# A change to a kernel

A Trainium2 kernel in raw Bass. Each change is traced through the code before it is run; then its result is given, and at the end why.

## The reference

~~~python
import numpy as np
import jax
import jax.numpy as jnp
def _softmax(x, axis=-1):
    return jax.nn.softmax(x, axis=axis)
def _gelu(x):
    return jax.nn.gelu(x, approximate=True)
def _silu(x):
    return jax.nn.silu(x)
def _sigmoid(x):
    return jax.nn.sigmoid(x)
def _layernorm(x, axis=-1, eps=1e-05):
    m = jnp.mean(x, axis=axis, keepdims=True)
    v = jnp.var(x, axis=axis, keepdims=True)
    return (x - m) / jnp.sqrt(v + eps)
def _scatter_add(tgt, idx, src, axis=0):
    return tgt.at[idx].add(src)
def _segment_sum(src, seg, n):
    return jax.ops.segment_sum(src, seg, n)
kernel_name = 'mk_adj_resnorm_d1_adj_r2_84101d'
def setup_inputs(seed: int=0):
    np.random.seed(seed)
    _w = jnp.asarray
    def _rec_inputs():
        import jax
        import jax.numpy as jnp
        _gk = jax.random.key(seed)
        x = -0.0005207 + 1.001 * jax.random.normal(jax.random.fold_in(_gk, 1), (4096, 128), jnp.float32)
        _a = jax.random.bernoulli(jax.random.fold_in(_gk, 2), 0.00195312, (4096, 4096))
        _a = jnp.logical_or(_a, jnp.swapaxes(_a, -1, -2))
        _a = jnp.logical_or(_a, jnp.eye(4096, dtype=bool))
        _af = _a.astype(jnp.float32)
        _af = _af * jax.random.uniform(jax.random.fold_in(_gk, 3), (4096, 4096), jnp.float32, 0.05, 5.41998)
        adj = _af
        return (x, adj)
    x, adj = _rec_inputs()
    def _L0_gnn_setup():
        import jax, jax.numpy as jnp
        import numpy as np
        N = 4096
        C = 128
        key = jax.random.key(seed)
        k1, k2, k3 = jax.random.split(key, 3)
        x = jax.random.normal(k1, (N, C), dtype=jnp.float32)
        evals = jax.random.uniform(k2, (N,), dtype=jnp.float32)
        evecs = jax.random.normal(k3, (N, N), dtype=jnp.float32)
        t = jnp.ones((1,), dtype=jnp.float32)
        return {'x': x, 'evals': evals, 'evecs': evecs, 't': t}
    _L0_gnn_all = _L0_gnn_setup()
    _L0_gnn_in = {k: v for k, v in _L0_gnn_all.items() if k in ('evals', 't')}
    del _L0_gnn_all
    return {'x': x, 'adj': adj, 'L0_gnn_evals': _L0_gnn_in['evals'], 'L0_gnn_t': _L0_gnn_in['t']}
def reference(x, adj, L0_gnn_evals, L0_gnn_t):
    import jax
    import jax.numpy as jnp
    def _L0_gnn_ref(x, evals, evecs, t):
        import jax, jax.numpy as jnp
        import numpy as np
        N = 4096
        C = 128
        t_eff = jnp.clip(t[0], 1e-08, None)
        x_spec = jnp.einsum('nk,nc->kc', evecs, x)
        coefs = jnp.exp(-evals * t_eff)[:, None]
        out = jnp.einsum('nk,kc->nc', evecs, coefs * x_spec)
        return out
    x = _layernorm(x + _L0_gnn_ref(x, L0_gnn_evals, adj, L0_gnn_t), axis=-1)
    return x
_drawn_inputs = setup_inputs
def setup_inputs(seed=0):
    import zlib
    import numpy as np
    out = dict(_drawn_inputs(seed))
    spreads = {}
    factors = {}
    for name, (base, spread) in spreads.items():
        noise = np.random.default_rng([zlib.crc32(name.encode()), seed]).standard_normal(out[name].shape)
        drawn = base * np.exp(spread * noise) if base else spread * noise
        out[name] = jnp.asarray(drawn.astype(out[name].dtype))
    for name, factor in factors.items():
        out[name] = (out[name] * factor).astype(out[name].dtype)
    return out
~~~

## The kernel

This version passes the check below. Lines that stand in the diff are not repeated here, as marked.

~~~python
from contextlib import ExitStack
import concourse.bass as bass
from concourse import mybir
F32 = mybir.dt.float32
F32R = mybir.dt.float32r
ACT = mybir.ActivationFunctionType
ALU = mybir.AluOpType
P = 128
SQ = 32
N = 4096
C = 128
KB = 512
JT = KB // P
PAIR = 2 * P
GROUP = 2 * PAIR
BLOCKS = N // KB
# ... lines 17 to 25 stand in the diff
        def sb(name, shape, dt=F32):
            return ctx.enter_context(nc.sbuf_tensor(name, shape, dt))
        def pb(name, shape):
            return ctx.enter_context(nc.psum_tensor(name, shape, F32))
        def sem(name):
            return ctx.enter_context(nc.semaphore(name))
        raw = sb("raw", [P, RAW, 2 * KB])
        a_hi = sb("a_hi", [P, 2, 2 * KB], F32R)
        a_lo = sb("a_lo", [P, 2, 2 * KB], F32R)
        x_hi = sb("x_hi", [P, N // P * C], F32R)
        x_lo = sb("x_lo", [P, N // P * C], F32R)
        at_hi = sb("at_hi", [P, JT, QUARTERS * GROUP], F32R)
        at_lo = sb("at_lo", [P, JT, QUARTERS * GROUP], F32R)
        b_raw = sb("b_raw", [P, 2, 2 * KB])
# ... lines 40 to 45 stand in the diff
        y_lo = sb("y_lo", [P, JT, C], F32R)
        outT = sb("outT", [P, N])
        ident = sb("ident", [P, P])
        coef = sb("coef", [P, N // P])
        t_col = sb("t_col", [P, 1])
        neg_t = sb("neg_t", [P, 1])
        stat6 = sb("stat6", [P, 4, 6])
        mean_var = sb("mean_var", [P, 2, 4, 2])
        var_eps = sb("var_eps", [P, 2, 4])
        std = sb("std", [P, 2, 4])
        rstd = sb("rstd", [P, 2, 4])
        shift = sb("shift", [P, 2, 4])
        ps_spec = pb("ps_spec", [P, KB])
        ps_y = pb("ps_y", [P, JT, C])
        ps_t = pb("ps_t", [P, 2, JT, PAIR])
        ps_out = pb("ps_out", [P, 2, GROUP])
        identity_zeroed = sem("identity_zeroed")
        identity_ready = sem("identity_ready")
        evals_loaded = sem("evals_loaded")
        t_loaded = sem("t_loaded")
# ... lines 66 to 72 stand in the diff
        hi_ready = sem("hi_ready")
        lo_v_ready = sem("lo_v_ready")
        lo_g_ready = sem("lo_g_ready")
        spec_done = sem("spec_done")
        turned = [sem(f"turned{k}") for k in range(2)]
# ... lines 78 to 86 stand in the diff
        y_hi_ready = sem("y_hi_ready")
        y_ready = sem("y_ready")
# ... lines 89 to 95 stand in the diff
        std_ready = sem("std_ready")
# ... lines 97 to 103 stand in the diff
        out_groups = out.rearrange("(g m p) c -> g p m c", m=GROUP // P, p=P)
        XQ = N // QUARTERS // P * C
        x_stage = [b_raw[:, 0], b_raw[:, 1],
                   b_sq[:, 0].rearrange("p j n -> p (j n)"), b_sq[:, 1].rearrange("p j n -> p (j n)")]
        def k_tiles(cols):
# ... lines 109 to 116 stand in the diff
                if unroll:
                    for q in range(QUARTERS - 1):
                        quarter(b, q, first, last, False)
                else:
                    with eng.Fori(0, QUARTERS - 1) as q:
                        quarter(b, q, first, last, False)
                quarter(b, QUARTERS - 1, first, last, True)
            one(0, True, False)
            with eng.Fori(1, BLOCKS - 1) as b:
                one(b, False, False)
            one(BLOCKS - 1, False, True)
        block = ctx.enter_context(nc.Block())
        @block.sync
        def _(sp):
            def load_pair(i, b, q):
# ... lines 132 to 143 stand in the diff
                        sp.wait_ge(b_turned, u * 2 + (i - 9))
                        load_strips(i, u // QUARTERS - 1, u % QUARTERS)
                    sp.wait_ge(lo_v_ready, u * 4 + (i - 3))
                    sp.wait_ge(lo_g_ready, u * 4 + (i - 3))
                    if i < 2:
                        sp.wait_ge(turned[i], u)
                    load_pair(i, u // QUARTERS, u % QUARTERS)
            def load_x(n):
                sp.dma_start(x_stage[n].rearrange("p (m c) -> p m c", c=C), x_quarters[n])\
                    .then_inc(x_loaded[n], 16)
            for i in range(RAW):
                load_pair(i, 0, 0)
                if i == 0:
                    load_x(0)
            load_x(1)
            load_quarter(1, strips=False)
            load_x(2)
# ... lines 161 to 167 stand in the diff
                if i < 2:
                    sp.wait_ge(turned[i], QUARTERS)
                sp.wait_ge(lo_v_ready, 4 * QUARTERS + i - 3)
                sp.wait_ge(lo_g_ready, 4 * QUARTERS + i - 3)
                load_pair(i, 1, 0)
# ... lines 173 to 204 stand in the diff
            def split_strips(b, q, k):
                act.wait_ge(b_turned, b * 8 + q * 2 + (k - 7))
                if k == 0:
                    act.wait_ge(group_added, b * GROUPS + q * 2)
                nc.scalar.activation(bt_hi[:, :, k * PAIR:(k + 1) * PAIR], b_sq[:, k], ACT.Copy)\
                    .then_inc(bt_hi_ready, 1)
# ... lines 211 to 218 stand in the diff
                    if i >= 2:
                        act.wait_ge(turned[i - 2], b * QUARTERS + q + 1)
                        if i == 2 and not first:
                            act.wait_ge(group_done, (b - 1) * GROUPS + q * 2 + 1)
                        nc.scalar.activation(at_hi[:, :, bass.ds(q * GROUP + (i - 2) * PAIR, PAIR)],
                                             ps_t[:, i - 2], ACT.Copy).then_inc(at_hi_ready, 1)
                    if end and i == 3:
                        act.wait_ge(spec_done, b * 16 + 16)
# ... lines 227 to 271 stand in the diff
                quarter(0, q, True, False, q == QUARTERS - 1)
            with pool.Fori(1, BLOCKS - 1) as b:
                with pool.Fori(0, QUARTERS) as q:
# ... lines 275 to 303 stand in the diff
                scale = coef[:, bass.ds((b - 1) * JT, JT)].unsqueeze(2).to_broadcast([P, JT, C])
                nc.vector.tensor_tensor(y_full, ps_y[:], scale, ALU.mult).then_inc(y_full_ready, 1)
            def split_y(b):
                dve.wait_ge(y_full_ready, b)
                nc.vector.tensor_copy(y_hi[:], y_full).then_inc(y_hi_ready, 1)
                dve.wait_ge(y_hi_ready, b)
                nc.vector.tensor_tensor(y_lo[:], y_full, y_hi[:].bitcast(F32), ALU.subtract).then_inc(y_ready, 1)
            def add_group(b, g, bank):
                dve.wait_ge(group_done, (b - 1) * GROUPS + g + 1)
                dve.wait_ge(group_added, b * GROUPS + g - (GROUPS - 1))
                sums = outT[:, bass.ds(g * GROUP, GROUP)]
                nc.vector.tensor_tensor(sums, sums, ps_out[:, bank], ALU.add).then_inc(group_added, 1)
            def turn_strips(b, q, k, begins=False):
# ... lines 317 to 324 stand in the diff
            def begin(b, first):
                if not first:
                    split_y(b)
# ... lines 328 to 340 stand in the diff
                        dve.wait_ge(at_hi_ready, b * 8 + q * 2 + (i - 1))
                        cols = bass.ds(q * GROUP + (i - 2) * PAIR, PAIR)
                        nc.vector.tensor_tensor(at_lo[:, :, cols], ps_t[:, i - 2], at_hi[:, :, cols].bitcast(F32),
                                                ALU.subtract).then_inc(at_lo_ready, 1)
                    if end and i == 3:
                        turn_strips(b, q + 1, 1, begins=first)
                        if not first:
                            add_group(b, q * 2 + 1, 1)
                        make_y(b + 1)
                        if not last:
                            low_ahead(i)
                        continue
                    if not (last and end and i >= 2):
                        low_ahead(i)
                    if first and i == 1 and not end:
                        round_x(q + 1)
                    if i >= 2 and not (first and not end):
                        turn_strips(b, q + 1, i - 2, begins=first)
                    if i == 3 and not first:
                        add_group(b, q * 2 + 1, 1)
            for q in range(QUARTERS):
                quarter(0, q, True, False, q == QUARTERS - 1)
            with dve.Fori(1, BLOCKS - 1) as b:
                begin(b, False)
                with dve.Fori(0, QUARTERS - 1) as q:
                    quarter(b, q, False, False, False)
                quarter(b, QUARTERS - 1, False, False, True)
            begin(BLOCKS - 1, False)
            with dve.Fori(0, QUARTERS - 1) as q:
# ... lines 370 to 383 stand in the diff
                for m in range(4):
                    s = nc.vector.bn_aggr(mean_var[:, g % 2, m, :], stat6[:, m, :])
                s.then_inc(mean_ready, 1)
            def row_var_eps(g):
                dve.wait_ge(mean_ready, g + 1)
                nc.vector.tensor_scalar_add(var_eps[:, g % 2], mean_var[:, g % 2, :, 1], EPS).then_inc(var_ready, 1)
            def row_rstd(g):
                dve.wait_ge(std_ready, g + 1)
                if g >= 2:
                    dve.wait_ge(normed, g - 1)
                nc.vector.reciprocal(rstd[:, g % 2], std[:, g % 2]).then_inc(rstd_ready, 1)
            def row_shift(g):
                dve.wait_ge(rstd_ready, g + 1)
# ... lines 397 to 419 stand in the diff
        def _(pe):
            pe.wait_ge(identity_ready, 1)
            def turn_pair(i):
                for n in range(2):
                    tile = k_tiles(raw[:, i, n * KB:(n + 1) * KB])
                    for j in range(JT):
                        last = nc.tensor.transpose(ps_t[:, i, j, n * P:(n + 1) * P], tile[:, j], ident[:])
                last.then_inc(turned[i], 1)
            def spectrum(b, q, i):
                count = b * 16 + q * 4 + (i + 1)
                if isinstance(b, int) and b == 0:
# ... lines 431 to 467 stand in the diff
            def turn_spectrum(b):
                pe.wait_ge(xspec_ready, b)
# ... lines 470 to 475 stand in the diff
            def begin(b, first):
                if not first:
                    turn_spectrum(b)
# ... lines 479 to 484 stand in the diff
                    if i >= 2 and not (last and end):
                        pe.wait_ge(raw_loaded[i - 2], (b * QUARTERS + q + 2) * 16)
                        pe.wait_ge(at_lo_ready, b * 8 + q * 2 + (i - 1))
# ... lines 488 to 506 stand in the diff
    import numpy as np
    import concourse.bacc as bacc
    from concourse.bass_utils import run_bass_kernel_spmd
    nc = bacc.Bacc("TRN2", target_bir_lowering=False, num_devices=1)
    arrays, args = {}, []
    for name in _INS:
        a = np.ascontiguousarray(inputs[name])
        arrays[f"in_{name}"] = a
        args.append(nc.dram_tensor(f"in_{name}", a.shape, mybir.dt.from_np(a.dtype), kind="ExternalInput").ap())
    result = nc.dram_tensor("out_0", (N, C), F32, kind="ExternalOutput").ap()
    build(nc, *args, result)
    return run_bass_kernel_spmd(nc, [arrays], core_ids=[0]).results[0]["out_0"]
~~~

## The check

Each version is built for the chip and then run in the instruction-level simulator with its race detector on. The run must end, and the outputs must be finite and agree with the reference within bounds. A version can fail by a data race, a semaphore race, a deadlock, NaN or inf, wrong values, a read of memory that it has not written, or a refusal by the build. The simulator fills memory that was never written with NaN and refuses most reads of bytes that still belong to an earlier tile. The race detector takes semaphore waits and drains, with what follows from them, as order. Queue order serves between TensorE's matmuls and transposes, except in the row-tile case below; on another engine it does not order a compute instruction's write after an earlier compute instruction's read, whatever the distance. It also counts as data races, when nothing orders them, two engines on one PSUM bank and 32-partition quadrant, reads included; two matmuls from different row tiles of one tiling mode into one bank and quadrant; and two Pool instructions in which different Q7 cores both read or both write the same 16 partitions, the cores being counted from each operand's start partition. A wait on an engine's compute instruction covers its earlier compute instructions. Most reads of SBUF or PSUM bytes last written under another tensor's name are refused, padding included.

## Change 1, to the kernel above

~~~diff
--- before.py
+++ after.py
@@ -17,9 +17,12 @@
 GROUPS = N // GROUP
 QUARTERS = GROUPS // 2
 RAW = 4
+ROW_SLOTS = 4
 V_COLS = 448
 EPS = 1e-5
 T_MIN = 1e-8
+ODD_AT = [2, 4, 6, 7]
+LAST_ORDER = [0, 2, 1, 4, 3, 6, 5, 7]
 def build(nc, x, adj, evals, t, out):
     ctx = ExitStack()
     with ctx:
@@ -40,6 +43,8 @@
         b_sq = sb("b_sq", [P, 2, JT, PAIR])
         bt_hi = sb("bt_hi", [P, JT, GROUP], F32R)
         bt_lo = sb("bt_lo", [P, JT, GROUP], F32R)
+        bt_hi_pairs = bt_hi[:].rearrange("p (i j) n -> p i (j n)", i=2)
+        bt_lo_pairs = bt_lo[:].rearrange("p (i j) n -> p i (j n)", i=2)
         xspec = sb("xspec", [P, KB])
         y_full = xspec[:].rearrange("p (j c) -> p j c", c=C)
         y_hi = sb("y_hi", [P, JT, C], F32R)
@@ -66,7 +71,7 @@
         neg_t_ready = sem("neg_t_ready")
         coef_ready = sem("coef_ready")
         x_loaded = [sem(f"x_loaded{n}") for n in range(QUARTERS)]
-        x_back = [sem(f"x_back{n}") for n in range(QUARTERS)]
+        x_turned = sem("x_turned")
         x_hi_ready = sem("x_hi_ready")
         x_lo_ready = sem("x_lo_ready")
         raw_loaded = [sem(f"raw_loaded{i}") for i in range(RAW)]
@@ -78,9 +83,10 @@
         at_hi_ready = sem("at_hi_ready")
         at_lo_ready = sem("at_lo_ready")
         b_loaded = [sem(f"b_loaded{k}") for k in range(2)]
+        c_loaded = [sem(f"c_loaded{k}") for k in range(2)]
         b_turned = sem("b_turned")
         bt_hi_ready = sem("bt_hi_ready")
-        bt_lo_ready = sem("bt_lo_ready")
+        bt_lo_ready = [sem(f"bt_lo_ready{k}") for k in range(2)]
         xspec_ready = sem("xspec_ready")
         xspec_turned = sem("xspec_turned")
         y_full_ready = sem("y_full_ready")
@@ -89,7 +95,6 @@
         group_done = sem("group_done")
         group_added = sem("group_added")
         rows_turned = sem("rows_turned")
-        rows_ready = sem("rows_ready")
         stats_ready = sem("stats_ready")
         mean_ready = sem("mean_ready")
         var_ready = sem("var_ready")
@@ -97,7 +102,7 @@
         rstd_ready = sem("rstd_ready")
         norm_ready = sem("norm_ready")
         normed = sem("normed")
-        stored = sem("stored")
+        stored = [sem(f"stored{n}") for n in range(ROW_SLOTS)]
         adj_pairs = adj.rearrange("(r t p) k -> r p t k", t=2, p=P)
         adj_strips = adj.rearrange("(r s n) k -> r n s k", s=PAIR // SQ, n=SQ)
         x_quarters = x.rearrange("(g m p) c -> g p m c", g=QUARTERS, p=P)
@@ -109,8 +114,19 @@
             return cols.rearrange("p (k j) -> p j k", j=JT)
         def final_bank(g):
             return ps_t[:, (g // 2) % 2, 2 * (g % 2):2 * (g % 2) + 2, :].rearrange("p j n -> p (j n)")
-        def rows(g):
-            return raw[:, g // 2, (g % 2) * GROUP:(g % 2 + 1) * GROUP]
+        def rows(s):
+            return raw[:, 2 + s // 2 % 2, (s % 2) * GROUP:(s % 2 + 1) * GROUP]
+        def a_slot(i, first):
+            i = i % 4 if first else i % 2
+            if i < 2:
+                return a_hi[:, i], a_lo[:, i]
+            return bt_hi_pairs[:, i - 2], bt_lo_pairs[:, i - 2]
+        def strips_slot(o, k):
+            return (raw if o % 2 else b_raw)[:, k]
+        def odd_parts(o):
+            if o % 2 == 0:
+                return bt_hi[:], bt_lo[:]
+            return tuple(m[:].rearrange("p i (j n) -> p (i j) n", n=GROUP) for m in (a_hi, a_lo))
         def over_blocks(eng, begin, quarter, unroll=False):
             def one(b, first, last):
                 begin(b, first)
@@ -132,12 +148,13 @@
                 sp.dma_start(raw[:, i].rearrange("p (t k) -> p t k", t=2),
                              adj_pairs[bass.ds(q * 4 + i, 1), :, :, bass.ds(b * KB, KB)]
                              .rearrange("r p t k -> p (r t) k")).then_inc(raw_loaded[i], 16)
-            def load_strips(k, b, q):
+            def load_strips(k, b, q, slot=None, loaded=b_loaded):
+                slot = b_raw[:, k] if slot is None else slot
                 strips = adj_strips[bass.ds(q * 4 + 2 + k, 1), :, :, bass.ds(b * KB, KB)]
                 for a in range(P // SQ):
                     src = strips[:, :, :, a * P:(a + 1) * P]
-                    sp.dma_start(b_raw[a * SQ:(a + 1) * SQ, k].rearrange("n (s c) -> n s c", c=P),
-                                 src.rearrange("r n s c -> n (r s) c")).then_inc(b_loaded[k], 16)
+                    sp.dma_start(slot[a * SQ:(a + 1) * SQ].rearrange("n (s c) -> n s c", c=P),
+                                 src.rearrange("r n s c -> n (r s) c")).then_inc(loaded[k], 16)
             def load_quarter(u, strips=True):
                 for i in range(RAW):
                     if i < 2 and strips:
@@ -161,7 +178,8 @@
             load_x(3)
             load_quarter(2, strips=False)
             load_quarter(3, strips=False)
-            sp.wait_ge(x_lo_ready, 2)
+            sp.wait_ge(x_lo_ready, QUARTERS // 2)
+            sp.wait_ge(x_turned, GROUPS // 2)
             for k in range(2):
                 load_strips(k, 0, 0)
             for i in range(RAW):
@@ -173,32 +191,32 @@
             with sp.Fori(QUARTERS + 1, BLOCKS * QUARTERS) as u:
                 load_quarter(u)
             last = BLOCKS * QUARTERS
-            for u in range(last, last + QUARTERS):
+            for o in range(QUARTERS):
                 for k in range(2):
-                    sp.wait_ge(b_turned, u * 2 + (k - 9))
-                    load_strips(k, BLOCKS - 1, u % QUARTERS)
-                if u == last:
-                    for n in range(QUARTERS):
-                        if n < 2:
-                            sp.wait_ge(turned[n], u)
-                        sp.wait_ge(lo_v_ready, u * 4 + (n - 3))
-                        sp.wait_ge(lo_g_ready, u * 4 + (n - 3))
-                        sp.dma_start(raw[:, n].rearrange("p (m c) -> p m c", c=C), x_quarters[n])\
-                            .then_inc(x_back[n], 16)
-            for g in range(GROUPS):
-                sp.wait_ge(normed, g + 1)
-                sp.dma_start(out_groups[g], rows(g).rearrange("p (m c) -> p m c", c=C)).then_inc(stored, 16)
-            sp.wait_ge(stored, 16 * GROUPS)
+                    if o == 1:
+                        sp.wait_ge(lo_v_ready, last * 4 + (k - 3))
+                        sp.wait_ge(lo_g_ready, last * 4 + (k - 3))
+                        sp.wait_ge(turned[k], last)
+                    else:
+                        before = last + o - (1 if o == 0 else 2)
+                        sp.wait_ge(b_turned, (before - QUARTERS) * 2 + k + 1)
+                    load_strips(k, BLOCKS - 1, o, strips_slot(o, k), c_loaded if o % 2 else b_loaded)
+            for s in range(GROUPS):
+                sp.wait_ge(normed, s + 1)
+                sp.dma_start(out_groups[LAST_ORDER[s]], rows(s).rearrange("p (m c) -> p m c", c=C))\
+                    .then_inc(stored[s % ROW_SLOTS], 16)
+            for n in range(ROW_SLOTS):
+                sp.wait_ge(stored[n], 16 * GROUPS // ROW_SLOTS)
         @block.scalar
         def _(act):
             act.dma_start(coef[:].rearrange("p (b j) -> p b j", j=JT),
                           evals.rearrange("(b p j) -> p b j", p=P, j=JT)).then_inc(evals_loaded, 16)
             act.dma_start(t_col[:], t.rearrange("(a b) -> a b", a=1).to_broadcast([P, 1])).then_inc(t_loaded, 16)
-            def round_pair(i):
-                nc.scalar.activation(a_hi[:, i % 2], raw[:, i % RAW], ACT.Copy).then_inc(hi_ready, 1)
+            def round_pair(i, first):
+                nc.scalar.activation(a_slot(i, first)[0], raw[:, i % RAW], ACT.Copy).then_inc(hi_ready, 1)
             for i in range(2):
                 act.wait_ge(raw_loaded[i], 16)
-                round_pair(i)
+                round_pair(i, True)
             act.wait_ge(evals_loaded, 16)
             act.wait_ge(neg_t_ready, 1)
             nc.scalar.activation(coef[:], coef[:], ACT.Exp, scale=neg_t[:]).then_inc(coef_ready, 1)
@@ -211,8 +229,11 @@
             def quarter(b, q, first, last, end):
                 def round_ahead(i):
                     act.wait_ge(raw_loaded[(i + 2) % RAW], (b * QUARTERS + q + (i + 2) // RAW + 1) * 16)
-                    act.wait_ge(spec_done, b * 16 + q * 4 + (i + 1))
-                    round_pair(i + 2)
+                    if not first:
+                        act.wait_ge(spec_done, b * 16 + q * 4 + (i + 1))
+                    elif q * 4 + i >= 2:
+                        act.wait_ge(spec_done, q * 4 + i - 1)
+                    round_pair(i + 2, first)
                 for i in range(4):
                     if i < 2 and not first:
                         split_strips(b, q, i)
@@ -227,45 +248,70 @@
                         nc.scalar.activation(xspec[:], ps_spec[:], ACT.Copy).then_inc(xspec_ready, 1)
                     if not (last and end and i >= 2):
                         round_ahead(i)
-            over_blocks(act, lambda b, first: None, quarter)
-            for g in range(GROUPS + 2):
-                if g % 2 == 0 and g < GROUPS:
-                    for k in range(2):
-                        split_strips(BLOCKS, g // 2, k)
-                if g < 2:
-                    continue
-                n = g - 2
-                act.wait_ge(var_ready, n + 1)
-                nc.scalar.activation(std[:, n % 2], var_eps[:, n % 2], ACT.Sqrt).then_inc(std_ready, 1)
-                act.wait_ge(norm_ready, n + 1)
+                    if first and i < 2:
+                        g = 2 * q + i
+                        act.wait_ge(x_turned, g + 1)
+                        nc.scalar.activation(outT[:, g * GROUP:(g + 1) * GROUP], ps_out[:, i], ACT.Copy)\
+                            .then_inc(group_added, 1)
+            for q in range(QUARTERS):
+                quarter(0, q, True, False, q == QUARTERS - 1)
+            with act.Fori(1, BLOCKS - 1) as b:
+                with act.Fori(0, QUARTERS - 1) as q:
+                    quarter(b, q, False, False, False)
+                quarter(b, QUARTERS - 1, False, False, True)
+            with act.Fori(0, QUARTERS - 1) as q:
+                quarter(BLOCKS - 1, q, False, True, False)
+            quarter(BLOCKS - 1, QUARTERS - 1, False, True, True)
+            def odd_hi(o):
+                if o == 0:
+                    act.wait_ge(group_done, (BLOCKS - 1) * GROUPS)
+                elif o >= 2:
+                    act.wait_ge(group_done, (BLOCKS - 1) * GROUPS + ODD_AT[o - 2] + 1)
+                for k in range(2):
+                    act.wait_ge(b_turned, (BLOCKS - 1) * 8 + o * 2 + k + 1)
+                    nc.scalar.activation(odd_parts(o)[0][:, :, k * PAIR:(k + 1) * PAIR], b_sq[:, k], ACT.Copy)\
+                        .then_inc(bt_hi_ready, 1)
+            def normalise(s):
+                act.wait_ge(norm_ready, s + 1)
+                if s >= ROW_SLOTS:
+                    act.wait_ge(stored[s % ROW_SLOTS], 16 * (s // ROW_SLOTS))
                 for m in range(4):
-                    row = nc.scalar.activation(rows(n)[:, m * C:(m + 1) * C], rows(n)[:, m * C:(m + 1) * C],
-                                               ACT.Identity, bias=shift[:, n % 2, m:m + 1],
-                                               scale=rstd[:, n % 2, m:m + 1])
+                    row = nc.scalar.activation(rows(s)[:, m * C:(m + 1) * C], final_bank(s)[:, m * C:(m + 1) * C],
+                                               ACT.Identity, bias=shift[:, s % 2, m:m + 1],
+                                               scale=rstd[:, s % 2, m:m + 1])
                 row.then_inc(normed, 1)
+            odd_hi(0)
+            odd_hi(1)
+            for s in range(GROUPS):
+                act.wait_ge(var_ready, s + 1)
+                nc.scalar.activation(std[:, s % 2], var_eps[:, s % 2], ACT.Sqrt).then_inc(std_ready, 1)
+                normalise(s)
+                if s in (1, 3):
+                    odd_hi(2 + s // 2)
         @block.gpsimd
         def _(pool):
             nc.gpsimd.memset(ident[:], 0.0).then_inc(identity_zeroed, 1)
             pool.wait_ge(identity_zeroed, 1)
             nc.gpsimd.affine_select(out=ident[:], in_=ident[:], compare_op=ALU.not_equal, fill=1.0, base=0,
                                     pattern=[[-1, P]], channel_multiplier=1).then_inc(identity_ready, 1)
-            def low_part(i):
-                nc.gpsimd.tensor_tensor(a_lo[:, i % 2, V_COLS:], raw[:, i % RAW, V_COLS:],
-                                        a_hi[:, i % 2, V_COLS:].bitcast(F32), ALU.subtract).then_inc(lo_g_ready, 1)
+            def low_part(i, first):
+                hi, lo = a_slot(i, first)
+                nc.gpsimd.tensor_tensor(lo[:, V_COLS:], raw[:, i % RAW, V_COLS:], hi[:, V_COLS:].bitcast(F32),
+                                        ALU.subtract).then_inc(lo_g_ready, 1)
             def low_x(n):
                 pool.wait_ge(x_hi_ready, n + 1)
                 cols = slice(n * XQ, (n + 1) * XQ)
                 nc.gpsimd.tensor_tensor(x_lo[:, cols], x_stage[n], x_hi[:, cols].bitcast(F32), ALU.subtract)\
                     .then_inc(x_lo_ready, 1)
             pool.wait_ge(hi_ready, 1)
-            low_part(0)
+            low_part(0, True)
             low_x(0)
             pool.wait_ge(hi_ready, 2)
-            low_part(1)
+            low_part(1, True)
             def quarter(b, q, first, last, end):
                 for i in range(2 if last and end else 4):
                     pool.wait_ge(hi_ready, b * 16 + q * 4 + (i + 3))
-                    low_part(i + 2)
+                    low_part(i + 2, first)
                     if first and i == 1 and not end:
                         low_x(q + 1)
             for q in range(QUARTERS):
@@ -275,29 +321,27 @@
                     quarter(b, q, False, False, False)
             for q in range(QUARTERS):
                 quarter(BLOCKS - 1, q, False, True, q == QUARTERS - 1)
-            for q in range(QUARTERS):
-                for k in range(2):
-                    pool.wait_ge(bt_hi_ready, BLOCKS * 8 + q * 2 + (k - 7))
-                    cols = slice(k * PAIR, (k + 1) * PAIR)
-                    nc.gpsimd.tensor_tensor(bt_lo[:, :, cols], b_sq[:, k], bt_hi[:, :, cols].bitcast(F32),
-                                            ALU.subtract).then_inc(bt_lo_ready, 1)
+            for o in range(QUARTERS):
+                pool.wait_ge(bt_hi_ready, (BLOCKS - 1) * 8 + o * 2 + 1)
+                hi, lo = odd_parts(o)
+                nc.gpsimd.tensor_tensor(lo[:, :, :PAIR], b_sq[:, 0], hi[:, :, :PAIR].bitcast(F32),
+                                        ALU.subtract).then_inc(bt_lo_ready[0], 1)
         @block.vector
         def _(dve):
-            def low_part(i):
-                nc.vector.tensor_tensor(a_lo[:, i % 2, :V_COLS], raw[:, i % RAW, :V_COLS],
-                                        a_hi[:, i % 2, :V_COLS].bitcast(F32), ALU.subtract).then_inc(lo_v_ready, 1)
+            def low_part(i, first):
+                hi, lo = a_slot(i, first)
+                nc.vector.tensor_tensor(lo[:, :V_COLS], raw[:, i % RAW, :V_COLS], hi[:, :V_COLS].bitcast(F32),
+                                        ALU.subtract).then_inc(lo_v_ready, 1)
             def round_x(n):
                 dve.wait_ge(x_loaded[n], 16)
                 nc.vector.tensor_copy(x_hi[:, n * XQ:(n + 1) * XQ], x_stage[n]).then_inc(x_hi_ready, 1)
-            for g in range(GROUPS):
-                nc.vector.memset(outT[:, g * GROUP:(g + 1) * GROUP], 0.0).then_inc(group_added, 1)
             dve.wait_ge(t_loaded, 16)
             nc.vector.tensor_scalar(neg_t[:], t_col[:], T_MIN, -1.0, ALU.max, ALU.mult).then_inc(neg_t_ready, 1)
             round_x(0)
             dve.wait_ge(hi_ready, 1)
-            low_part(0)
+            low_part(0, True)
             dve.wait_ge(hi_ready, 2)
-            low_part(1)
+            low_part(1, True)
             dve.wait_ge(coef_ready, 1)
             def make_y(b):
                 dve.wait_ge(xspec_turned, b)
@@ -317,8 +361,9 @@
                 dve.wait_ge(b_loaded[k], (b * 4 + q - 3) * (16 * P // SQ))
                 if begins:
                     dve.wait_ge(x_lo_ready, QUARTERS)
+                    dve.wait_ge(x_turned, GROUPS)
                 else:
-                    dve.wait_ge(bt_lo_ready, b * 8 + q * 2 + (k - 9))
+                    dve.wait_ge(bt_lo_ready[k], b * 4 + q - 4)
                 nc.vector.transpose(b_sq[:, k].rearrange("p j (s n) -> p s j n", n=SQ),
                                     b_raw[:, k].rearrange("p (s n j) -> p s j n", j=JT, n=SQ))\
                     .then_inc(b_turned, 1)
@@ -328,13 +373,13 @@
             def quarter(b, q, first, last, end):
                 def low_ahead(i):
                     dve.wait_ge(hi_ready, b * 16 + q * 4 + (i + 3))
-                    low_part(i + 2)
+                    low_part(i + 2, first)
                 for i in range(4):
                     if i < 2 and not first:
                         dve.wait_ge(bt_hi_ready, b * 8 + q * 2 + (i - 7))
                         cols = slice(i * PAIR, (i + 1) * PAIR)
                         nc.vector.tensor_tensor(bt_lo[:, :, cols], b_sq[:, i], bt_hi[:, :, cols].bitcast(F32),
-                                                ALU.subtract).then_inc(bt_lo_ready, 1)
+                                                ALU.subtract).then_inc(bt_lo_ready[i], 1)
                     if i == 2 and not first:
                         add_group(b, q * 2, 0)
                     if i >= 2:
@@ -370,14 +415,31 @@
                 quarter(BLOCKS - 1, q, False, True, False)
             quarter(BLOCKS - 1, QUARTERS - 1, False, True, True)
             split_y(BLOCKS)
-            def add_residual(g):
+            def turn_odd(o):
+                for k in range(2):
+                    dve.wait_ge((c_loaded if o % 2 else b_loaded)[k],
+                                (o // 2 + 1 if o % 2 else (BLOCKS - 1) * 4 + o // 2 + 1) * (16 * P // SQ))
+                    dve.wait_ge(bt_lo_ready[k], (BLOCKS - 1) * 4 + o)
+                    nc.vector.transpose(b_sq[:, k].rearrange("p j (s n) -> p s j n", n=SQ),
+                                        strips_slot(o, k).rearrange("p (s n j) -> p s j n", j=JT, n=SQ))\
+                        .then_inc(b_turned, 1)
+            def odd_lo(o):
+                dve.wait_ge(bt_hi_ready, (BLOCKS - 1) * 8 + o * 2 + 2)
+                hi, lo = odd_parts(o)
+                nc.vector.tensor_tensor(lo[:, :, PAIR:], b_sq[:, 1], hi[:, :, PAIR:].bitcast(F32),
+                                        ALU.subtract).then_inc(bt_lo_ready[1], 1)
+            def add_last(s):
+                dve.wait_ge(group_done, (BLOCKS - 1) * GROUPS + s + 1)
+                dve.wait_ge(group_added, BLOCKS * GROUPS)
+                g = LAST_ORDER[s]
+                sums = outT[:, g * GROUP:(g + 1) * GROUP]
+                nc.vector.tensor_tensor(sums, sums, ps_out[:, s % 2], ALU.add).then_inc(group_added, 1)
+            def row_stats(g):
                 dve.wait_ge(rows_turned, g + 1)
-                dve.wait_ge(x_back[g // 2], 16)
-                nc.vector.tensor_tensor(rows(g), rows(g), final_bank(g), ALU.add).then_inc(rows_ready, 1)
-            def row_stats(g):
-                dve.wait_ge(rows_ready, g + 1)
+                if g >= 1:
+                    dve.wait_ge(mean_ready, g)
                 for m in range(4):
-                    s = nc.vector.bn_stats(stat6[:, m, :], rows(g)[:, m * C:(m + 1) * C])
+                    s = nc.vector.bn_stats(stat6[:, m, :], final_bank(g)[:, m * C:(m + 1) * C])
                 s.then_inc(stats_ready, 1)
             def row_mean_var(g):
                 dve.wait_ge(stats_ready, g + 1)
@@ -397,23 +459,24 @@
                 nc.vector.scalar_tensor_tensor(out=shift[:, g % 2], in0=mean_var[:, g % 2, :, 0], scalar=-1.0,
                                                in1=rstd[:, g % 2], op0=ALU.mult, op1=ALU.mult)\
                     .then_inc(norm_ready, 1)
-            for g in range(GROUPS + 1):
-                if g >= 1:
-                    add_residual(g - 1)
-                if g < GROUPS:
-                    add_group(BLOCKS, g, g % 2)
-                if g >= 1:
-                    row_stats(g - 1)
-                if g >= 2:
-                    row_rstd(g - 2)
-                if g >= 1:
-                    row_mean_var(g - 1)
-                if g >= 2:
-                    row_shift(g - 2)
-                if g >= 1:
-                    row_var_eps(g - 1)
-                if g < GROUPS - 2:
-                    turn_strips(BLOCKS, g // 2 + 1, g % 2)
+            odd_lo(0)
+            for s in range(GROUPS + 1):
+                if s < GROUPS:
+                    add_last(s)
+                if s >= 1:
+                    row_stats(s - 1)
+                if s >= 2:
+                    row_rstd(s - 2)
+                if s >= 1:
+                    row_mean_var(s - 1)
+                if s >= 2:
+                    row_shift(s - 2)
+                if s >= 1:
+                    row_var_eps(s - 1)
+                if s in (0, 2, 4):
+                    turn_odd(s // 2 + 1)
+                if s in (1, 3, 5):
+                    odd_lo(s // 2 + 1)
             row_rstd(GROUPS - 1)
             row_shift(GROUPS - 1)
         @block.tensor
@@ -431,37 +494,40 @@
                     pe.wait_ge(x_lo_ready, q + 1)
                 pe.wait_ge(lo_v_ready, count)
                 pe.wait_ge(lo_g_ready, count)
+                hi, lo = a_slot(i, isinstance(b, int) and b == 0)
                 for n in range(2):
                     tile = slice((q * 8 + i * 2 + n) * P, (q * 8 + i * 2 + n + 1) * P)
                     cols = slice(n * KB, (n + 1) * KB)
                     opens = q == 0 and i == 0 and n == 0
                     closes = q == QUARTERS - 1 and i == 3 and n == 1
-                    nc.tensor.matmul(ps_spec[:], x_hi[:, tile], a_hi[:, i % 2, cols], start=opens, stop=False)
-                    nc.tensor.matmul(ps_spec[:], x_hi[:, tile], a_lo[:, i % 2, cols], start=False, stop=False)
-                    last = nc.tensor.matmul(ps_spec[:], x_lo[:, tile], a_hi[:, i % 2, cols], start=False,
-                                            stop=closes)
+                    nc.tensor.matmul(ps_spec[:], x_hi[:, tile], hi[:, cols], start=opens, stop=False)
+                    nc.tensor.matmul(ps_spec[:], x_hi[:, tile], lo[:, cols], start=False, stop=False)
+                    last = nc.tensor.matmul(ps_spec[:], x_lo[:, tile], hi[:, cols], start=False, stop=closes)
                 last.then_inc(spec_done, 1)
-            def synthesis_half(b, q, h):
+            def synthesis_half(b, q, h, step=None):
                 odd, half = h // 2, h % 2
+                step = q * 2 + odd if step is None else step
+                bank = step % 2
                 if half == 0:
-                    pe.wait_ge(group_added, b * GROUPS + q * 2 + odd - 1)
+                    pe.wait_ge(group_added, b * GROUPS + step - 1)
                     pe.wait_ge(y_hi_ready, b)
                     if odd:
-                        pe.wait_ge(bt_lo_ready, b * 8 + q * 2 - 6)
+                        for k in range(2):
+                            pe.wait_ge(bt_lo_ready[k], b * 4 + q - 3)
                     else:
                         pe.wait_ge(at_lo_ready, b * 8 + q * 2 - 6)
                 if odd:
-                    hi, lo = bt_hi[:], bt_lo[:]
+                    hi, lo = odd_parts(q if isinstance(b, int) and b == BLOCKS else 0)
                 else:
                     hi, lo = (m[:, :, q * GROUP:(q + 1) * GROUP] for m in (at_hi, at_lo))
                 js = range(2 * half, 2 * half + 2)
                 for j in js:
-                    nc.tensor.matmul(ps_out[:, odd], y_hi[:, j], hi[:, j], start=j == 0, stop=False)
-                    nc.tensor.matmul(ps_out[:, odd], y_hi[:, j], lo[:, j], start=False, stop=False)
+                    nc.tensor.matmul(ps_out[:, bank], y_hi[:, j], hi[:, j], start=j == 0, stop=False)
+                    nc.tensor.matmul(ps_out[:, bank], y_hi[:, j], lo[:, j], start=False, stop=False)
                 if half == 0:
                     pe.wait_ge(y_ready, b)
                 for j in js:
-                    product = nc.tensor.matmul(ps_out[:, odd], y_lo[:, j], hi[:, j], start=False,
+                    product = nc.tensor.matmul(ps_out[:, bank], y_lo[:, j], hi[:, j], start=False,
                                                stop=j == JT - 1)
                 if half == 1:
                     product.then_inc(group_done, 1)
@@ -470,6 +536,15 @@
                 for j in range(JT):
                     last = nc.tensor.transpose(ps_y[:, j], k_tiles(xspec[:])[:, j], ident[:])
                 last.then_inc(xspec_turned, 1)
+            def turn_x(n):
+                if n:
+                    pe.wait_ge(group_added, 2 * n)
+                for k in range(2):
+                    for m in range(4):
+                        lo = (k * 4 + m) * C
+                        last = nc.tensor.transpose(ps_out[:, k, m * P:(m + 1) * P], x_stage[n][:, lo:lo + C],
+                                                   ident[:])
+                    last.then_inc(x_turned, 1)
             for i in range(2):
                 pe.wait_ge(raw_loaded[i], 16)
                 turn_pair(i)
@@ -479,6 +554,9 @@
             def quarter(b, q, first, last, end):
                 for i in range(4):
                     spectrum(b, q, i)
+                    if first and i == 0:
+                        pe.wait_ge(x_loaded[q], 16)
+                        turn_x(q)
                     if not first:
                         for h in ([i] if q or i > 1 else [[], [0, 1]][i]):
                             synthesis_half(b, q, h)
@@ -488,19 +566,20 @@
                         turn_pair(i - 2)
             over_blocks(pe, begin, quarter, unroll=True)
             turn_spectrum(BLOCKS)
-            def turn_rows(g):
-                pe.wait_ge(group_added, BLOCKS * GROUPS + g + 1)
-                if g >= 4:
-                    pe.wait_ge(rows_ready, g - 3)
+            def turn_rows(s):
+                pe.wait_ge(group_added, BLOCKS * GROUPS + s + 1)
+                if s >= 4:
+                    pe.wait_ge(normed, s - 3)
                 for m in range(4):
-                    lo = g * GROUP + m * P
-                    last = nc.tensor.transpose(final_bank(g)[:, m * P:(m + 1) * P], outT[:, lo:lo + P], ident[:])
+                    lo = LAST_ORDER[s] * GROUP + m * P
+                    last = nc.tensor.transpose(final_bank(s)[:, m * P:(m + 1) * P], outT[:, lo:lo + P], ident[:])
                 last.then_inc(rows_turned, 1)
-            for g in range(GROUPS):
+            for s in range(GROUPS):
+                g = LAST_ORDER[s]
                 for half in range(2):
-                    synthesis_half(BLOCKS, g // 2, 2 * (g % 2) + half)
-                if g >= 1:
-                    turn_rows(g - 1)
+                    synthesis_half(BLOCKS, g // 2, 2 * (g % 2) + half, step=s)
+                if s >= 1:
+                    turn_rows(s - 1)
             turn_rows(GROUPS - 1)
 _INS = ["x", "adj", "L0_gnn_evals", "L0_gnn_t"]
 def kernel(**inputs):
~~~

### Trace

1. The hunks in order.
- Constants: ROW_SLOTS=4, ODD_AT, LAST_ORDER. Views bt_hi_pairs and bt_lo_pairs give [P,2,1024] of bt_hi/bt_lo.
- Semaphores: x_back, rows_ready dropped; x_turned, c_loaded[2] added; bt_lo_ready split per k; stored split in four.
- Helpers: rows(s) in raw slots 2,3; a_slot gives four slots in block 0; strips_slot and odd_parts put odd last strips in raw[0:2] and a_hi/a_lo.
- SP: early wait on x_turned, tail loads, stores.
- ACT: round_ahead waits, copies ps_out to outT in block 0, odd_hi, normalise from PSUM.
- Pool and DVE: low parts by a_slot, memset of outT removed, turn_odd, odd_lo, add_last, row_stats on PSUM, residual removed.
- PE: turn_x, step banks, reordered tail.

2. Shapes. bt_hi is [P,4,512], so "p (i j) n -> p i (j n)" is contiguous with rows of 1024. a_hi [P,2,1024] becomes [P,4,512]. Both are views of one tensor, so no other name's bytes are read. No SBUF is added. PSUM is 1+1+4+2 = 8 banks, unchanged.

3. Do block 0's four slots get overwritten early? Pair p=q*4+i+2 takes slot p%4, last used by p-4, whose spectrum is count p-3 = q*4+i-1. The line is `act.wait_ge(spec_done, q * 4 + i - 1)`, and pairs 2,3 are first uses. Spectrum waits on lo_v_ready and lo_g_ready, which covers the DVE and Pool reads. Pairs 16,17 take a_slot(4)/(5), which are a_hi[0], a_hi[1]; block 1 reads those with i%2. Pair 18 then waits for spec_done 17, which frees slot 0.

4. Is bt_hi free for block 1's strips while pairs 14,15 sat there? ACT has `act.wait_ge(spec_done, b * 16 + 16)` at the end of block 0, before split_strips(1,0,0). DVE's bt_lo write waits on bt_hi_ready. Ordered.

5. The removed memset: who writes outT first? turn_x(n) transposes x_stage[n] into ps_out[:, k], 4×128 columns, and ACT copies group 2n+k. Row n*1024+(k*4+m)*128+p lands at column m*128+p of that group, which is right. PE waits `group_added, 2 * n` before reusing both banks; ACT waits x_turned g+1 per bank. All eight groups are written by the end of block 0, and x is thus the residual.

6. Could group_added be raced, now that ACT does 1..8 and DVE does 9 on? split_strips(1,0,0) waits group_added ≥ 8; DVE needs its bt_hi_ready before add_group(1,0) at i=2. So DVE's ninth increment follows ACT's eighth. PE step 0 of block 1 waits 7 (group 6, bank 0 read), step 1 waits 8 (bank 1).

7. x_stage reuse. b_raw is reloaded after `x_lo_ready, QUARTERS // 2` and `x_turned, GROUPS // 2`, covering stages 0 and 1. b_sq is first transposed into after x_lo_ready 4 and x_turned 8. For deadlock in block 0: SP issues load_x(0), load_x(1), then quarter 1, needing only quarter 0's lows. ACT at (0,i=0) rounds pair 2 before waiting for x_turned 1, which needs spectrum(0,0,0) on pair 0. Progress holds; at q=3, turn_x(3) needs group_added 6, from quarter 2.

8. Split bt_lo_ready. turn_strips of strip u=b*4+q-4 needs count u, the value written. PE odd needs u+1 = b*4+q-3. In the tail Pool raises [0] from 28 to 32; its first waits bt_hi_ready 57, after ACT's group_done 56, which PE reached after bt_lo_ready[0] ≥ 28. So DVE's increments precede Pool's.

9. Tail loads. b_turned after the main loop covers strips 0..27 (56), and strip 28 gives 57,58. o=0 waits 55+k; o=2 waits 57+k; o=3 waits 59+k, the turn of o=1. o=1 into raw[k] waits lo counts 125+k and turned[k] 32, freeing the last quarter's slot. Load counts: b_loaded 29 and 30 units of 64 for o=0,2; c_loaded 1 and 2. Each later load on a semaphore follows the turn that waited on the earlier one, so one slot's transfers never mix.

10. odd_hi targets. o=0 in bt waits group_done 56, the last main reader. o=1 in a_hi follows ACT's own spec_done 128 wait. o=2 waits 56+2+1=59, step 2 being g=1 (o=0). o=3 waits 61, step 4 being g=3 (o=1). ODD_AT agrees with LAST_ORDER. b_sq[k] is rewritten only after bt_lo_ready[k] 28+o, which also implies ACT's read.

11. Deadlock in the tail? DVE s=0: add_last(0), then turn_odd(1). ACT finishes odd_hi(1) on that, before its normalise loop. DVE s=1: stats(0), var 0, odd_lo(1). ACT sqrt(0), then DVE s=2 shift(0), turn_odd(2). At s=3 row_shift(1) precedes odd_lo(2); ACT needs norm_ready 2, then does odd_hi(2). At s=5 row_shift(3) precedes odd_lo(3), and ACT's odd_hi(3) follows normalise(3). PE step 6 needs o=2, step 7 o=3, both by then available; turn_rows(4) after step 5 needs normed 1, available from s=2. SP's o=3 load needs b_turned 60, from s=0, so stores are not blocked.

12. PSUM in the tail. ps_out bank is s%2; step s waits 64+s-1, freeing the previous add. final_bank(s) is bank s%4 of ps_t. turn_rows(s) waits normed s-3, and ACT's read follows norm_ready, hence DVE's statistics read. No two engines meet in a bank. The Trainium skill's PSUM page says any two engines in one bank and quadrant collide, reads too; these waits exclude that. The first four turn_rows wait group_added 65+, after all at_lo reads in DVE's order.

13. Same-engine statistics hazards. stat6 rewrite: `dve.wait_ge(mean_ready, g)` was added, and is needed now rows_ready is gone. mean_var slot reuse: row_rstd(s-2) waits std_ready s-1, issued by ACT after it waited norm_ready s-2, which shift(s-3) raised; it precedes mean_var(s-1). var_eps and std reuse follow the same chain. rstd and shift reuse wait on normed g-1.

14. rows(s) writes raw[2], raw[3]. The former Pool, DVE and ACT readers finish before spectrum, hence before norm_ready. Slot reuse at s≥4 waits stored[s%4] 16. The final waits are 32 each, two stores per slot. out_groups[LAST_ORDER[s]] matches turn_rows' columns.

15. Operands: bn_stats and the Identity activation each read one PSUM tensor and write SBUF, which those engines may do; Pool touches only SBUF. Riskiest access is ACT writing odd strips over a_hi and bt_hi while PE may still read; the group_done waits with ODD_AT and spec_done 128 close it. Nothing remained open, so a pass is forecast.

Verdict before the run: it passes the check (chance of passing: 88 in 100).

### Result

The version passed the check.

## Why change 1 passed

A near version failed with a semaphore race:

~~~text
SemaphoreRace: Activation (I-681) waits for semaphore $148 stored >= 16, which can be met by SP (I-290) (incremented it to 16) and also by SP (I-296) (incremented it to 64): on hardware the wait may pass after either.
~~~

From that version to this one:

~~~diff
--- before.py
+++ after.py
@@ -103,5 +103,5 @@
         norm_ready = sem("norm_ready")
         normed = sem("normed")
-        stored = sem("stored")
+        stored = [sem(f"stored{n}") for n in range(ROW_SLOTS)]
         adj_pairs = adj.rearrange("(r t p) k -> r p t k", t=2, p=P)
         adj_strips = adj.rearrange("(r s n) k -> r n s k", s=PAIR // SQ, n=SQ)
@@ -205,6 +205,7 @@
                 sp.wait_ge(normed, s + 1)
                 sp.dma_start(out_groups[LAST_ORDER[s]], rows(s).rearrange("p (m c) -> p m c", c=C))\
-                    .then_inc(stored, 16)
-            sp.wait_ge(stored, 16 * GROUPS)
+                    .then_inc(stored[s % ROW_SLOTS], 16)
+            for n in range(ROW_SLOTS):
+                sp.wait_ge(stored[n], 16 * GROUPS // ROW_SLOTS)
         @block.scalar
         def _(act):
@@ -274,5 +275,5 @@
                 act.wait_ge(norm_ready, s + 1)
                 if s >= ROW_SLOTS:
-                    act.wait_ge(stored, 16 * (s - ROW_SLOTS + 1))
+                    act.wait_ge(stored[s % ROW_SLOTS], 16 * (s // ROW_SLOTS))
                 for m in range(4):
                     row = nc.scalar.activation(rows(s)[:, m * C:(m + 1) * C], final_bank(s)[:, m * C:(m + 1) * C],
~~~

The near version broke at reuse of the four output slots. `rows(s)` repeats every four steps, and SP issues stores 0 to 3 as `normed` rises, without waiting for earlier stores to land.

In the near version all of them raised one `stored`. ACT's first wait there, at s=4, is `16 * (s - ROW_SLOTS + 1)` = 16. The message says that wait "can be met by SP (I-290) (incremented it to 16) and also by SP (I-296) (incremented it to 64)"; these are likely stores 0 and 3. A count of 16 therefore did not show that slot 0 had been read out.

The rule is in the message, and the Trainium skill's DMA page agrees: up to 16 engines of a transfer finish independently, so transfers sharing a semaphore can fill each other's count. It asks for one semaphore per in-flight slot.

Here `.then_inc(stored[s % ROW_SLOTS], 16)` gives each slot its own. `stored[0]` receives only stores 0 and 4. Store 4 waits for `normed` 5, which ACT raises after its wait `16 * (s // ROW_SLOTS)` = 16 on `stored[0]`. Only store 0 can meet it; slots 1 to 3 follow alike. SP's closing waits ask 16 * 8 // 4 = 32 of each. The chip was not run.

The trace in hindsight. The forecast was right. Step 14 decided it with the right slots and counts (16, then 32), but it did not ask whether several stores in flight could meet one wait, which is what the split of `stored` closes.

Step 7 is false in "needing only quarter 0's lows": `load_quarter(1)` also has `sp.wait_ge(turned[i], u)` with u=1 for i < 2. Step 9 is false in "b_turned after the main loop covers strips 0..27 (56)": the last quarter itself calls `turn_strips(b, q + 1, ...)`, so the count is 58 there. Step 13 is false in "is needed now rows_ready is gone": `row_var_eps(g - 1)`, which DVE runs before `row_stats(g)`, already waits for `mean_ready` g, so the added wait only repeats it.

The pass settles, in the simulator, the doubts about deadlock in steps 7 and 11 and about the reuse of `bt_hi`, `a_hi` and the PSUM banks.

To carry over. When stores from rotating slots can be in flight together, check that no wait for a slot can be met before that slot's transfer has landed; here a semaphore per slot, with the next store on it issued after the wait, does this.
